# A change to a kernel

A Trainium2 kernel in raw Bass. Each change is traced through the code before it is run; then its result is given, and at the end why.

## The inputs

The reference program's inputs, by name, type and shape:

~~~text
x: float32 [16, 256, 128]
ctx_1024: float32 [16, 64, 128]
itok_BxS2_0_99: int32 [16, 64]
mask_1x1xSxS2_if1: int32 [1, 1, 256, 64]
mask_Bx1xSxS2_ff1: float32 [16, 1, 256, 64]
L0_xattn_Wq: float32 [128, 128]
L0_xattn_Wk: float32 [128, 128]
L0_xattn_Wv: float32 [128, 128]
L0_xattn_Wo: float32 [128, 128]
L0_xattn_bo: float32 [128]
L0_ffn_ln_g: float32 [128]
L0_ffn_ln_b: float32 [128]
L0_ffn_aw1: float32 [128, 512]
L0_ffn_ab1: float32 [512]
L0_ffn_aw2: float32 [512, 128]
L0_ffn_ab2: float32 [128]
L0_ffn_gate_w: float32 [128, 6]
L0_ffn_gate_b: float32 [6]
L0_ffn_ew1: float32 [6, 128, 256]
L0_ffn_eb1: float32 [6, 256]
L0_ffn_ew2: float32 [6, 256, 128]
L0_ffn_eb2: float32 [6, 128]
L0_ffn_gens: float32 [4, 128, 128]
L0_ffn_gc_w: float32 [256, 1]
L0_ffn_gc_b: float32 [1]
L1_xattn_Wq: float32 [128, 128]
L1_xattn_bq: float32 [128]
L1_xattn_Wk: float32 [128, 128]
L1_xattn_bk: float32 [128]
L1_xattn_Wv: float32 [128, 128]
L1_xattn_bv: float32 [128]
L1_xattn_Wo: float32 [128, 128]
L1_xattn_bo: float32 [128]
L1_ffn_Wg: float32 [128, 16]
L1_ffn_W1: float32 [16, 128, 256]
L1_ffn_b1: float32 [16, 256]
L1_ffn_W2: float32 [16, 256, 128]
L1_ffn_b2: float32 [16, 128]
L2_xattn_wq: float32 [128, 128]
L2_xattn_bq: float32 [128]
L2_xattn_wk: float32 [128, 128]
L2_xattn_bk: float32 [128]
L2_xattn_wv: float32 [128, 128]
L2_xattn_bv: float32 [128]
L2_xattn_wo: float32 [128, 128]
L2_xattn_bo: float32 [128]
L2_ffn_q_node_w: float32 [15, 128]
L2_ffn_q_node_b: float32 [15]
L2_ffn_q_w1: float32 [16, 128, 64]
L2_ffn_q_b1: float32 [16, 64]
L2_ffn_q_w2: float32 [16, 64, 128]
L2_ffn_q_b2: float32 [16, 128]
L2_ffn_k_node_w: float32 [15, 128]
L2_ffn_k_node_b: float32 [15]
L2_ffn_k_w1: float32 [16, 128, 64]
L2_ffn_k_b1: float32 [16, 64]
L2_ffn_k_w2: float32 [16, 64, 128]
L2_ffn_k_b2: float32 [16, 128]
L2_ffn_v_node_w: float32 [15, 128]
L2_ffn_v_node_b: float32 [15]
L2_ffn_v_w1: float32 [16, 128, 64]
L2_ffn_v_b1: float32 [16, 64]
L2_ffn_v_w2: float32 [16, 64, 128]
L2_ffn_v_b2: float32 [16, 128]
L3_xattn_Wq: float32 [16, 128, 8]
L3_xattn_bq: float32 [16, 8]
L3_xattn_Wk: float32 [16, 128, 8]
L3_xattn_bk: float32 [16, 8]
L3_xattn_Wv: float32 [16, 128, 8]
L3_xattn_bv: float32 [16, 8]
L3_xattn_Wo: float32 [128, 128]
L3_xattn_bo: float32 [128]
L3_ffn_weight_int8: int8 [128, 128]
L3_ffn_weight_scale: float32 [128, 1]
L3_ffn_bias: float32 [128]
~~~

## The kernel

This version passes the check below. Parts that the changes do not touch are left out, as marked.

~~~python
from contextlib import ExitStack
import concourse.bass as bass
from concourse import mybir
F32 = mybir.dt.float32
F32R = mybir.dt.float32r
BF16 = mybir.dt.bfloat16
I32 = mybir.dt.int32
I8 = mybir.dt.int8
ALU = mybir.AluOpType
ACT = mybir.ActivationFunctionType
AX = mybir.AxisListType
P = 128
B, S, SK = 16, 256, 64
T = B * S // P
TB = S // P
H, HD = 16, 8
CH = H * SK // P
VW = 2 * HD + 2
HR = P // 4
NH, NQ = H // 4, 4
# ... lines 21 to 32 left out
    def __call__(self, ins, base=0):
# ... lines 34 to 39 left out
class Core:
    def __init__(self, nc, ctx, A, layouts):
        self.nc, self.ctx, self.A, self.lay = nc, ctx, A, layouts
        self.X = self.sb("X", [P, T, P])
        self.MV = self.sb("MV", [P, T, 2])
        self.RS = self.sb("RS", [P, T])
        self.RR = self.sb("RR", [P, T])
        self.pack = {}
    def sb(self, name, shape, dt=F32):
        return self.ctx.enter_context(self.nc.sbuf_tensor(name, shape, dt))
# ... lines 50 to 64 left out
    def sb(self, name, shape, dt=F32):
        return self.stack.enter_context(self.nc.sbuf_tensor(f"{self.name}_{name}", shape, dt))
# ... lines 67 to 83 left out
def token_scales(core, st, var, out, tag, at=slice(0, T)):
# ... lines 85 to 91 left out
    def on_vector(dve):
        dve.tensor_scalar(ve[:, at], var[:, at], EPS, None, ALU.add).then_inc(s_ve, 1)
        dve.wait_ge(s_sd, 1)
        link = Chain(dve, s_own)
        link(dve.reciprocal(out[:, at], sd[:, at]))
# ... lines 97 to 101 left out
DONE = T - 4
READY, LATE = slice(0, DONE), slice(DONE, T)
# ... lines 104 to 108 left out
def prep_parts(core, L, key_mask, st, pk, pv, between=None, on_act=2):
# ... lines 110 to 128 left out
    def on_scalar(act):
        for n in range(2):
            for g in range(NQ):
                act.wait_ge(s_k, NQ * n + g + 1)
                act.activation(KS[0:3 * HR, g, 512 * n:512 * n + 512], pk[g % 2][0:3 * HR, :], ACT.Identity,
                               bias=w("bk3")[0:3 * HR, g:g + 1]).then_inc(s_kt, 1)
# ... lines 135 to 169 left out
def prep_mha(core, L, key_mask, statistics=False):
    with Stage(core, f"prep{L}") as st:
# ... lines 172 to 174 left out
        if statistics:
            bn, s_bn = st.sb("bn", [P, GT * NG // 2, 6]), st.sem("bn")
            def between(dve, n):
                q, late = divmod(n, 2)
                if late:
                    dve.wait_ge(s_bn, q + 1)
                    for t in range(GT * q, GT * q + GT):
                        dve.bn_aggr(core.MV[:, t, :], bn[:, t, :])
# ... lines 183 to 208 left out
    sb = lambda name, shape, dt=F32: stack.enter_context(core.nc.sbuf_tensor(f"{name}{L}", shape, dt))
# ... lines 210 to 217 left out
        link = Chain(dve, s_own)
# ... lines 219 to 227 left out
class Rotations:
# ... lines 229 to 232 left out
    def __init__(self, core, st, rising, falling, third, fourth, parts):
# ... lines 234 to 244 left out
        self.s_pe, self.s_dve, self.s_own = ([st.sem(f"rot_{n}{h}") for h in range(2)] for n in ("pe", "dve", "own"))
# ... lines 246 to 294 left out
    def on_scalar(self, act, k):
# ... lines 296 to 298 left out
        act.activation(out, self.gens, ACT.Copy, scale=2.0 ** -SQUARINGS / (TAYLOR - k)).then_inc(self.s_part, 1)
# ... lines 300 to 342 left out
def mha(core, L, mask=None, key_mask=False, gather=False):
    X, MV, RS = core.X, core.MV, core.RS
# ... lines 345 to 351 left out
    QB, KB, QT = 3, 4, 4
    QS = QT * P
    SC = HD ** -0.5
    with Stage(core, f"mha{L}") as st:
# ... lines 356 to 363 left out
        PT = [core.XH[:, 16 * u:16 * u + 16, :].rearrange("p (c t) d -> p c (t d)", c=CH) for u in range(2)]
# ... lines 365 to 372 left out
        NB = st.sb("NB", [P, T])
# ... lines 374 to 398 left out
        names = "nb xh bo k xTp xT qp qh q S nm nh nx nTp nT ST G P O OT V rc at aTp aT Y X bn msk zt one zero qw mw ve sd rs gx gbn aggr".split()
# ... lines 400 to 403 left out
        if key_mask:
            rot = Rotations(core, st, pST[:].rearrange("p c s -> p (c s)"), pS[:].rearrange("p h k -> p (h k)"),
                            pQ[:], pST[:].rearrange("p c s -> p (c s)")[:, 0:512], core.XH[:].rearrange("p t d -> p (t d)"))
# ... lines 407 to 451 left out
        def _(pe):
# ... lines 453 to 519 left out
            def output(t):
# ... lines 521 to 523 left out
                pe.matmul(pY, aT[t % 2][:], w("wo"), start=True, stop=True).then_inc(s["Y"], 1)
# ... lines 525 to 554 left out
        def _(act):
# ... lines 556 to 559 left out
            def normalise(t):
                if t % QT == 0:
                    need(act, s["xTp"], quad(t))
                if t in first_of:
                    act.wait_ge(s["nb"], first_of[t])
                act.activation(xh[:, t % QT, :], X[:, t, :], ACT.Identity, bias=NB[:, t:t + 1], scale=RS[:, t:t + 1]).then_inc(s["xh"], 1)
# ... lines 566 to 569 left out
            def q_evac(q):
                act.wait_ge(s["qp"], q + 1)
                need(act, s["qw"], LW * q)
                act.activation(qh[:], pQ[:], ACT.Identity, bias=w("bq")).then_inc(s["qh"], 1)
# ... lines 574 to 577 left out
            def exponentials(b, i):
# ... lines 579 to 588 left out
                act.activation(PT[b % PB][:, CU * i:CU * i + CU, :], pST[:], ACT.Exp, scale=SC).then_inc(s["P"], 1)
# ... lines 590 to 593 left out
            def heads_T(t):
                act.wait_ge(s["aTp"], t + 1)
                need(act, s["Y"], t - 1)
# ... lines 597 to 606 left out
            for t in range(FIRST, LAST):
# ... lines 608 to 623 left out
                if t == T + 7 or (key_mask and t == T + 8):
                    act.wait_ge(s["ve"], len(groups) + t - T - 6)
                    act.activation(sd[:, READY], ve[:, READY], ACT.Sqrt).then_inc(s["sd"], 1)
# ... lines 627 to 630 left out
        def _(pool):
            def gathers(q):
                need(pool, s_g[q % 4], 16 * QT * (q // 4))
                for t in range(QT * q, QT * q + QT):
                    pool.indirect_dma_start(core.XH[:, t, :], None, core.ys[:, :], bass.IndirectOffsetOnAxis(ap=core.slots[:, t:t + 1], axis=0),
# ... lines 636 to 672 left out
        def _(dve):
            def pipeline(masked):
# ... lines 675 to 713 left out
                for t in range(FIRST, LAST):
# ... lines 715 to 718 left out
                    if live(t - HT):
                        r = t - HT
                        dve.wait_ge(s["V"], r + 1)
                        dve.reciprocal(rc[r % 2][:], pVc[:, :, 2 * HD:VW]).then_inc(s["rc"], 1)
# ... lines 723 to 730 left out
                    if live(t - HT - 1):
                        x = t - HT - 1
                        dve.wait_ge(s["Y"], x + 1)
                        dve.wait_ge(s["bo"], x // TB + 1)
                        dve.tensor_tensor(X[:, x, :], pY, X[:, x, :], ALU.add).then_inc(s["X"], 1)
# ... lines 736 to 744 left out
                    if live(t - HT - 1):
                        dve.wait_ge(s["bn"], x + 1)
                        ins = dve.bn_aggr(MV[:, x, :], bn[x % 2][:])
                        if x == DONE - 1:
                            ins.then_inc(s["aggr"], 1)
                    if t == T + 7:
                        dve.wait_ge(s["aggr"], 1)
                        dve.tensor_scalar(ve[:, READY], MV[:, READY, 1], EPS, None, ALU.add).then_inc(s["ve"], 1)
                    if t == T + 8:
                        refined(len(groups) + 1, RS[:, READY])
                        if key_mask:
                            rs_link(dve.tensor_tensor(NB[:, READY], MV[:, READY, 1], RS[:, READY], ALU.mult))
                            rs_link(dve.tensor_tensor(NB[:, READY], NB[:, READY], RS[:, READY], ALU.mult))
                            dve.tensor_scalar(ve[:, READY], NB[:, READY], EPS, None, ALU.add).then_inc(s["ve"], 1)
                    if key_mask and t == T + 9:
                        refined(len(groups) + 2, core.RR[:, READY])
                        dve.tensor_tensor(core.RR[:, READY], core.RR[:, READY], RS[:, READY], ALU.mult)
# ... lines 762 to 764 left out
            def arrive(q):
                n = q if gather else q - NG // 2
                need(dve, s["gbn"], n)
                if gather:
                    dve.wait_ge(s_g[q % 4], 16 * QT * (q // 4 + 1))
                    x4 = X[:, QT * q:QT * q + QT, :]
                    dve.tensor_tensor(x4, x4, core.XH[:, QT * q:QT * q + QT, :], ALU.add).then_inc(s["gx"], 1)
# ... lines 772 to 778 left out
                for j in range(QT):
                    ins = dve.bn_aggr(MV[:, QT * q + j, :], gbn[:, j, :])
                rs_link(ins)
            def refined(k, out):
                at = READY
                dve.wait_ge(s["sd"], k)
                rs_link(dve.reciprocal(out, sd[:, at]))
# ... lines 786 to 789 left out
            def scales(k):
                lo, hi = groups[k]
                at = slice(QT * lo, QT * hi)
                dve.tensor_scalar(ve[:, at], MV[:, at, 1], EPS, None, ALU.add).then_inc(s["ve"], 1)
                dve.wait_ge(s["sd"], k + 1)
                rs_link(dve.reciprocal(RS[:, at], sd[:, at]))
                rs_link(dve.tensor_tensor(nt[:, at], ve[:, at], RS[:, at], ALU.mult))
                rs_link(dve.tensor_tensor(nt[:, at], nt[:, at], RS[:, at], ALU.mult))
                rs_link(dve.tensor_scalar(nt[:, at], nt[:, at], -0.5, 1.5, ALU.mult, ALU.add))
                rs_link(dve.tensor_tensor(RS[:, at], RS[:, at], nt[:, at], ALU.mult))
                dve.scalar_tensor_tensor(NB[:, at], MV[:, at, 0], -1.0, RS[:, at], ALU.mult, ALU.mult).then_inc(s["nb"], 1)
# ... lines 801 to 833 left out
def prep_top(core):
    w = lambda n: core.w("top", n)
    with Stage(core, "ptop") as st:
# ... lines 837 to 852 left out
        def _(act):
            for n in range(2):
                act.wait_ge(s_k, 2 * n + 1)
                act.activation(core.KT[1][:, 512 * n:512 * n + 512], pk[:, n, :], ACT.Identity, bias=w("bk"))
                act.wait_ge(s_k, 2 * n + 2)
                src = pv[:, n, :].rearrange("p (b k) -> p b k", k=SK)
                for r in range(2):
                    ins = act.activation(VT[:, 8 * n:8 * n + 8, r, :], src, ACT.Identity, bias=w("bv"))
# ... lines 861 to 864 left out
def attention_top(core):
    X, MV, RS = core.X, core.MV, core.RS
# ... lines 867 to 869 left out
    with Stage(core, "top") as st:
        two = lambda name, shape: [st.sb(f"{name}{u}", shape) for u in range(2)]
        xh, xT, qT = two("xh", [P, TB, P]), two("xT", [P, S]), two("qT", [P, S])
# ... lines 873 to 882 left out
        names = "xh bo xTp xT qp q S sc top nm P pk PTp PT Y X bn own zero tick".split()
        s = {n: st.sem(n) for n in names}
        rs_act, rs_dve = token_scales(core, st, MV[:, :, 1], RS[:], "a")
        blk = st.block()
        @blk.tensor
        def _(pe):
# ... lines 889 to 897 left out
            def scores(b, u):
                need(pe, s["q"], b + 1)
                need(pe, s["sc"], b - 1)
                for j in range(TB):
                    ins = pe.matmul(pS[u][:, SK * j:SK * j + SK], qT[u][:, P * j:P * j + P],
                                    core.KT[1][:, bass.ds(SK * b, SK)], start=True, stop=True)
                ins.then_inc(s["S"], 1)
            def slot(b, u):
# ... lines 906 to 911 left out
                if live(b - 1):
# ... lines 913 to 916 left out
                    ins.then_inc(s["Y"], 1)
# ... lines 918 to 927 left out
        def _(act):
# ... lines 929 to 932 left out
            def q_evac(b, u):
                need(act, s["qp"], b + 1)
                need(act, s["S"], b - 1)
                act.activation(qT[u][:], pQ[:, 0:S], ACT.Identity, bias=w("bq")).then_inc(s["q"], 1)
            def slot(b, u):
                if live(b - 1):
                    need(act, s["PTp"], b)
                    need(act, s["Y"], b - 2)
                    act.activation(PT[1 - u][:], pT[:, 0:S], ACT.Copy).then_inc(s["PT"], 1)
                if live(b):
                    need(act, s["nm"], b + 1)
                    need(act, s["pk"], b - 1)
                    for j in range(TB):
                        ins = act.activation(pr[u][:, j, :], sc[u][:, j, :], ACT.Exp, bias=nm[u][:, j:j + 1])
# ... lines 947 to 950 left out
            rs_act(act)
# ... lines 952 to 956 left out
        def _(pool):
            def slot(b):
                need(pool, s["xh"], b + 1)
                xs = X[:, bass.ds(TB * b, TB), :]
                pool.tensor_tensor(xs, xs, w("bo").rearrange("p (t d) -> p t d", t=TB), ALU.add).then_inc(s["bo"], 1)
# ... lines 962 to 964 left out
        def _(dve):
            OWN = TB * 2 * (TOP // R8)
            def normalise(b, u, tiles=range(TB)):
                if 0 in tiles:
                    need(dve, s["xTp"], b - 1)
                for j in tiles:
                    t = TB * b + j
                    ins = dve.tensor_scalar(xh[u][:, j, :], X[:, t, :], MV[:, t, 0:1], RS[:, bass.ds(t, 1)], ALU.subtract, ALU.mult)
                if TB - 1 in tiles:
                    ins.then_inc(s["xh"], 1)
            def scaled(b, u):
                need(dve, s["S"], b + 1)
                need(dve, s["P"], b - 1)
                dve.tensor_scalar(sc[u][:], pS[u][:, 0:TB * SK].rearrange("p (t k) -> p t k", t=TB), float(P) ** -0.5, None,
                                  ALU.mult).then_inc(s["sc"], 1)
            def best8(b, u, r):
                if r == 0:
                    need_apart(dve, s["sc"], b + 1, s["tick"])
                else:
                    need_apart(dve, s["own"], OWN * b + 2 * TB * r, s["tick"])
                for j in range(TB):
                    dve.max(m8[u][:, j, r, :], (sc if r == 0 else wk)[u][:, j, :]).then_inc(s["own"], 1)
            def mark8(b, u, r):
                need_apart(dve, s["own"], OWN * b + 2 * TB * r + TB, s["tick"])
                if r == 0:
                    dve.tensor_scalar(nm[u][:], m8[u][:, :, 0, 0], -1.0, None, ALU.mult).then_inc(s["nm"], 1)
                for j in range(TB):
                    dve.match_replace(wk[u][:, j, :], m8[u][:, j, r, :], (sc if r == 0 else wk)[u][:, j, :], MARK).then_inc(s["own"], 1)
            def keep(b, u):
                need_apart(dve, s["own"], OWN * b + OWN, s["tick"])
# ... lines 995 to 1001 left out
                dve.reciprocal(rc[u][:], sm[u][:]).then_inc(s["top"], 1)
            def final(b, u, step):
                if step == 0:
                    need(dve, s["Y"], b + 1)
                    need(dve, s["bo"], b + 1)
                    need(dve, s["top"], b + 1)
                    for j in range(TB):
                        t = TB * b + j
                        ins = dve.scalar_tensor_tensor(X[:, t, :], pY[:, P * j:P * j + P], rc[u][:, j:j + 1], X[:, t, :], ALU.mult, ALU.add)
                    ins.then_inc(s["X"], 1)
                if step == 1:
                    need_apart(dve, s["X"], b + 1, s["tick"])
                    for j in range(TB):
                        ins = dve.bn_stats(bn[:, j, :], X[:, TB * b + j, :])
                    ins.then_inc(s["bn"], 1)
                if step == 2:
                    need_apart(dve, s["bn"], 2 * b + 1, s["tick"])
                    for j in range(TB):
                        ins = dve.bn_aggr(mv[:, j, :], bn[:, j, :])
                    ins.then_inc(s["bn"], 1)
                if step == 3:
                    need(dve, s["bn"], 2 * b + 2)
                    dve.tensor_scalar(MV[:, bass.ds(TB * b, TB), :], mv[:], 1.0, None, ALU.mult)
            def slot(b, u):
                if live(b):
                    scaled(b, u)
                for r in range(TOP // R8):
                    if live(b - 2) and r < 2:
                        final(b - 2, u, 2 * r)
                    if live(b):
                        best8(b, u, r)
                    if live(b - 2) and r < 2:
                        final(b - 2, u, 2 * r + 1)
# ... lines 1035 to 1047 left out
GT = 4
NG = T // GT
# ... lines 1050 to 1059 left out
def ffn_moe_rotated(core):
    X, MV, RS = core.X, core.MV, core.RS
# ... lines 1062 to 1064 left out
    with Stage(core, "ffn0") as st:
# ... lines 1066 to 1087 left out
        names = ("xn xhp xr xTp xT hi xs lg wt wTp wT in0 acc H h O cmb ab D pab z gt xf own df th z2 own2 own3 vv tick").split()
        s = {n: st.sem(n) for n in names}
        rs_act, rs_dve = token_scales(core, st, MV[:, :, 1], RS[:], "a", LATE)
# ... lines 1091 to 1097 left out
        def _(pe):
# ... lines 1099 to 1121 left out
            def up(g, u, p):
                if p == 0:
                    need(pe, s["xs"], g + 1)
# ... lines 1125 to 1171 left out
        def _(act):
            def x_evac(g, u):
                need(act, s["xTp"], g + 1)
                need(act, s["H"], 2 * NP * (g - 1))
                act.activation(xT[u][:], pX[:], ACT.Identity, bias=w("ln_b"), scale=w("ln_g")).then_inc(s["xT"], 1)
            def tanh_half(g):
                need(act, s["df"], g + 1)
                act.activation(sm[:, 5, :], sm[:, 4, :], ACT.Tanh, scale=0.5).then_inc(s["th"], 1)
# ... lines 1180 to 1186 left out
            def gate(g):
                need(act, s["z"], g + 1)
                act.activation(gz[:, 0, :], zz[:, 0, :], ACT.Tanh, scale=0.5).then_inc(s["gt"], 1)
            def group(g, u):
                for p in range(NP):
                    for c in range(2):
# ... lines 1193 to 1196 left out
                        act.activation(hid[p % 2][:, c, :], pH[c][:], ACT.Gelu, bias=b).then_inc(s["h"], 1)
# ... lines 1198 to 1214 left out
            rs_act(act)
# ... lines 1216 to 1236 left out
        def _(dve):
            GATE = 16
            def normalise(g, u):
                need(dve, s["xTp"], g - 1)
                need(dve, s["xr"], g - 1)
                for j in range(GT):
                    t = GT * g + j
                    ins = dve.tensor_scalar(xn[u][:, j, :], X[:, t, :], MV[:, t, 0:1], RR[:, bass.ds(t, 1)], ALU.subtract, ALU.mult)
                ins.then_inc(s["xn"], 1)
                for j in range(GT):
                    t = GT * g + j
                    ins = dve.tensor_scalar(xh[u][:, j, :], X[:, t, :], MV[:, t, 0:1], RS[:, bass.ds(t, 1)], ALU.subtract, ALU.mult)
                ins.then_inc(s["xhp"], 1)
            def split(g, u):
                need(dve, s["xT"], g + 1)
                need(dve, s["H"], 2 * NP * (g - 1))
                dve.tensor_copy(xTh[u][:], xT[u][:]).then_inc(s["hi"], 1)
                need(dve, s["hi"], g + 1)
                dve.tensor_tensor(xTl[u][:], xT[u][:], xTh[u][:], ALU.subtract).then_inc(s["xs"], 1)
            def gating(g, u, part):
                n = [(0, 7, 12)[part]]
                def link(ins):
                    n[0] += 1
                    ins.then_inc(s["own"], 1)
                    dve.wait_ge(s["own"], GATE * g + n[0])
# ... lines 1262 to 1313 left out
            def final(g, u):
                need(dve, s["gt"], g + 1)
                dve.tensor_scalar(gz[:, 1, :], gz[:, 0, :], 0.5, 0.5, ALU.mult, ALU.add).then_inc(s["own3"], 1)
                need(dve, s["own3"], g * 3 + 1)
                need(dve, s["D"], g + 1)
                need(dve, s["pab"], g + 1)
                for j in range(GT):
                    t = GT * g + j
                    ins = dve.scalar_tensor_tensor(X[:, t, :], acc[u][:, j, :], gz[:, 1, j:j + 1], X[:, t, :], ALU.mult, ALU.add)
                ins.then_inc(s["xf"], 1)
                need_apart(dve, s["xf"], g + 1, s["tick"])
                for j in range(GT):
                    ins = dve.bn_stats(bn[:, j, :], X[:, GT * g + j, :])
                ins.then_inc(s["own3"], 1)
                need_apart(dve, s["own3"], g * 3 + 2, s["tick"])
                for j in range(GT):
                    ins = dve.bn_aggr(mv[:, j, :], bn[:, j, :])
                ins.then_inc(s["own3"], 1)
                need(dve, s["own3"], g * 3 + 3)
                dve.tensor_scalar(MV[:, bass.ds(GT * g, GT), :], mv[:], 1.0, None, ALU.mult)
            def group(g, u):
# ... lines 1335 to 1337 left out
                for p in range(NE):
# ... lines 1339 to 1341 left out
                    if more(g):
                        if p == 1:
                            normalise(g + 1, 1 - u)
                        if p == 3:
                            split(g + 1, 1 - u)
                        if p >= 3:
                            gating(g + 1, 1 - u, p - 3)
                if past:
                    final(g - 1, 1 - u)
            normalise(0, 0)
            split(0, 0)
            rs_dve(dve)
            dve.tensor_tensor(v2[:, LATE], MV[:, LATE, 1], RS[:, LATE], ALU.mult).then_inc(s["vv"], 1)
            dve.wait_ge(s["vv"], 1)
            dve.tensor_tensor(v2[:, LATE], v2[:, LATE], RS[:, LATE], ALU.mult).then_inc(s["vv"], 1)
            dve.wait_ge(s["vv"], 2)
            rr_dve(dve)
            dve.tensor_tensor(RR[:, LATE], RR[:, LATE], RS[:, LATE], ALU.mult).then_inc(s["vv"], 1)
# ... lines 1360 to 1365 left out
            final(NG - 1, 1)
N1, H1 = 16, 256
CAP = -(-5 * T * P // (4 * N1))
# ... lines 1369 to 1371 left out
def route_top1(core, masks):
    X, MV, RS = core.X, core.MV, core.RS
# ... lines 1374 to 1377 left out
    with Stage(core, "route") as st:
        XH = core.XH
# ... lines 1380 to 1396 left out
        names = "xh xTp xT L own cnt tot thr dx ex mvp MTp rowsp dgr eqr ca prf zst sl zfill high piece t1 t2 t3 bw mix0 mix1".split()
        s = {n: st.sem(n) for n in names}
        s["scat"] = core.gpsimd_dma_sem("scattered")
        rs_act, rs_dve = token_scales(core, st, MV[:, :, 1], RS[:], "a")
# ... lines 1401 to 1411 left out
        def _(pe):
            def turn(g):
# ... lines 1414 to 1416 left out
                for j in range(GT):
                    ins = pe.transpose(pX[g % 2][:, P * j:P * j + P], XH[:, GT * g + j, :], ident)
# ... lines 1419 to 1450 left out
        def _(act):
            rs_act(act)
# ... lines 1453 to 1465 left out
            for n, rows in enumerate(MIXR):
# ... lines 1467 to 1473 left out
                act.activation(t3[q, :], t1[q, :], ACT.Identity, scale=core.w("tree", "part")[q, 0:1]).then_inc(s["t3"], 1)
            prep[1](act)
        @blk.vector
        def _(dve):
            link = Chain(dve, s["own"])
# ... lines 1479 to 1482 left out
            for g in range(NG):
                for t in range(GT * g, GT * g + GT):
                    ins = dve.tensor_scalar(XH[:, t, :], X[:, t, :], MV[:, t, 0:1], RS[:, t:t + 1], ALU.subtract, ALU.mult)
# ... lines 1486 to 1493 left out
            link(dve.reciprocal(vv[:], sm[:]))
# ... lines 1495 to 1529 left out
            def search(k):
# ... lines 1531 to 1535 left out
                dve.tensor_scalar(cand[:, 0:1], thr[:, 0:1], ge[:, 0:1], w("pow2")[:, bass.ds(k + 1, 1)], ALU.add, ALU.add).then_inc(s["own"], 1)
                dve.tensor_scalar(thr[:, 0:1], thr[:, 0:1], ge[:, 0:1], None, ALU.add).then_inc(s["thr"], 1)
                dve.wait_ge(s["own"], own0 + k + 1)
# ... lines 1539 to 1545 left out
            dve.tensor_scalar(dg[:, 0:N1], ident[0:N1, 0:N1], thr[0:N1, 0:1], None, ALU.mult).then_inc(s["own"], 1)
            link.n += 1
            dve.wait_ge(s["own"], link.n)
# ... lines 1549 to 1585 left out
        def _(sp):
# ... lines 1587 to 1593 left out
            for q in range(ZF):
                n = N1 * CAP // P // ZF
                sp.dma_start(core.xs[P * n * q:P * n * (q + 1), :].rearrange("(q p) d -> p q d", p=P),
# ... lines 1597 to 1605 left out
        def _(pool):
            pool.wait_ge(s["sl"], 1)
            pool.wait_ge(s["zfill"], 16 * ZF)
            for t in range(T):
                pool.indirect_dma_start(core.xs[:, :], bass.IndirectOffsetOnAxis(ap=slots[:, t:t + 1], axis=0), XH[:, t, :], None,
                                        bounds_check=N1 * CAP - 1, oob_is_err=False).then_inc(s["scat"], 16)
            pool.wait_ge(s["scat"], 16 * T)
def run_experts(core):
    X, MV = core.X, core.MV
# ... lines 1615 to 1618 left out
    with Stage(core, "exp") as st:
# ... lines 1620 to 1626 left out
        names = "xTp xT H h Yp Y b2".split()
# ... lines 1628 to 1632 left out
        def _(sp):
            for e in range(N1):
                v = e % XB
                need(sp, s["xTp"], e - XB + 1)
                sp.dma_start(xe[v][:, 0:2, :], core.xs[CAP * e:CAP * e + FULL, :].rearrange("(t p) d -> p t d", t=2)).then_inc(s_ld[v], 16)
                sp.dma_start(xe[v][0:CAP - FULL, 2, :], core.xs[CAP * e + FULL:CAP * e + CAP, :]).then_inc(s_ld[v], 16)
# ... lines 1639 to 1641 left out
        def _(pe):
# ... lines 1643 to 1653 left out
            def down(e):
                pe.wait_ge(s["h"], 2 * e + 2)
                need(pe, s["Y"], e - 1)
# ... lines 1657 to 1669 left out
        def _(act):
            for e in range(N1):
                for c in range(2):
                    act.wait_ge(s["H"], 2 * e + c + 1)
                    need(act, s["Yp"], e - 1)
                    act.activation(hid[e % 2][:, c, :], pH[2 * (e % 2) + c][:, 0:CAP], ACT.Gelu_apprx_tanh,
                                   bias=w("b1")[:, 2 * e + c:2 * e + c + 1]).then_inc(s["h"], 1)
        @blk.vector
        def _(dve):
# ... lines 1679 to 1682 left out
            def rows_out(e):
# ... lines 1684 to 1688 left out
                ins.then_inc(s["Y"], 1)
# ... lines 1690 to 1698 left out
        def _(pool):
            for e in range(N1):
                u = e % 2
                pool.wait_ge(s["Y"], e + 1)
# ... lines 1703 to 1706 left out
NT, LW, NLEAF = 3, 64, 16
# ... lines 1708 to 1712 left out
GT_P = GT * P
def tree_buffers(core, stack):
    sb = lambda name, shape, dt: stack.enter_context(core.nc.sbuf_tensor(name, shape, dt))
# ... lines 1716 to 1718 left out
def attention_trees(core):
    X, MV, RS = core.X, core.MV, core.RS
# ... lines 1721 to 1723 left out
    with Stage(core, "tree") as st:
# ... lines 1725 to 1733 left out
        qT, kT, vv = two("qT", [P, GT_P]), two("kT", [P, GT_P]), two("vv", [P, GT_P])
# ... lines 1735 to 1741 left out
        names = "xh xTp xT xs np own oh ohp sel zero H h lo c Y y vTp v S nm mx P PTp PT O rc X bn mv tick".split()
        s = {n: st.sem(n) for n in names}
        rs_act, rs_dve = token_scales(core, st, MV[:, :, 1], RS[:], "a", LATE)
# ... lines 1745 to 1747 left out
        def _(pe):
# ... lines 1749 to 1768 left out
            def hidden(g, u, k):
                m = STEPS * g + k
                p, c = divmod(k, NCH)
                if k == 0:
                    need(pe, s["xs"], g + 1)
# ... lines 1774 to 1780 left out
            def out(g, u, k):
# ... lines 1782 to 1793 left out
                if c == NCH - 1:
                    pe.matmul(bank[:], b2, sel[u][:, p, :], start=False, stop=True).then_inc(s["Y"], 1)
# ... lines 1796 to 1801 left out
            def scores(g, u, j):
# ... lines 1803 to 1806 left out
                pe.matmul(pS[:, 0:S], qT[u][:, P * j:P * j + P], kT[u][:, b0:b0 + S], start=True, stop=True).then_inc(s["S"], 1)
# ... lines 1808 to 1861 left out
        def _(act):
# ... lines 1863 to 1867 left out
            def x_evac(g, u):
                need(act, s["xTp"], g + 1)
                need(act, s["xs"], g)
                act.activation(xT[:], pX[:], ACT.Copy).then_inc(s["xT"], 1)
            def out(g, u, p):
                need(act, s["Y"], NT * g + p + 1)
# ... lines 1874 to 1877 left out
                act.activation((qT[u], kT[u], vT)[p][:], pY[(u + p) % 2][:], ACT.Copy).then_inc(s["y"], 1)
            def attention(g, u, k):
# ... lines 1880 to 1882 left out
                for j in range(GT):
                    t = GT * g + j
                    if k == 3 * j + 2:
# ... lines 1886 to 1888 left out
                        act.activation(pr[j % 2][:], pS[:, 0:S], ACT.Exp, bias=nm[j % 2][:, 0:1], scale=SC,
# ... lines 1890 to 1905 left out
            rs_act(act)
# ... lines 1907 to 1912 left out
        def _(dve):
            def normalise(g, u):
                need(dve, s["xTp"], g)
                for j in range(GT):
                    t = GT * g + j
                    ins = dve.tensor_scalar(xh[:, j, :], X[:, t, :], MV[:, t, 0:1], RS[:, bass.ds(t, 1)], ALU.subtract, ALU.mult)
                ins.then_inc(s["xh"], 1)
            LINKS = 5
            def route(g, u, step):
                def link(n, ins):
                    ins.then_inc(s["own"], 1)
                    need(dve, s["own"], LINKS * g + n)
# ... lines 1925 to 1927 left out
                if step == 1:
                    dve.tensor_tensor(xTl[u][:], xT[:], xTh[u][:], ALU.subtract).then_inc(s["xs"], 1)
                if step == 2:
                    need(dve, s["np"], g + 1)
                    nb = w("node_b").rearrange("p (n l) -> p n l", l=NLEAF).unsqueeze(1).to_broadcast([P, GT, NT, NLEAF])
                    link(2, dve.tensor_tensor(zs[:].rearrange("p (t n) l -> p t n l", n=NT),
                                              pX[:, 0:GT * NT * NLEAF].rearrange("p (t n l) -> p t n l", n=NT, l=NLEAF), nb, ALU.add))
                    dve.tensor_scalar(go[:, :, :, 1], zs[:], 0.0, None, ALU.is_ge)
                    link(3, dve.tensor_scalar(go[:, :, :, 0], zs[:], 0.0, None, ALU.is_lt))
                if step == 3:
                    link(4, dve.tensor_tensor(r2[:], go[:, :, 1:3, :], go[:, :, 0, :].unsqueeze(3).to_broadcast([P, GT * NT, 2, 2]), ALU.mult))
                    r2f = r2[:].rearrange("p t a b -> p t (a b)")
                    link(5, dve.tensor_tensor(r3[:], go[:, :, 3:7, :], r2f.unsqueeze(3).to_broadcast([P, GT * NT, 4, 2]), ALU.mult))
                    r3f = r3[:].rearrange("p t a b -> p t (a b)")
                    dve.tensor_tensor(r4[:], go[:, :, 7:15, :], r3f.unsqueeze(3).to_broadcast([P, GT * NT, 8, 2]), ALU.mult).then_inc(s["zero"], 1)
                if step == 4:
                    need(dve, s["zero"], g + 2)
                    need(dve, s["ohp"], 2 * g)
                    r4f = r4[:].rearrange("p t a b -> p t (a b)")
                    for j in range(GT):
                        leaves = r4f[:, NT * j:NT * j + NT, :].unsqueeze(2).to_broadcast([P, NT, 4, NLEAF])
                        ins = dve.tensor_copy(oh[:, j, 0:NT, :, :], leaves)
                    ins.then_inc(s["oh"], 1)
                if step in (5, 6):
                    n = step - 5
                    need(dve, s["ohp"], 2 * g + n + 1)
                    for p in ((0, 1), (2,))[n]:
                        dve.tensor_scalar(sel[u][:, p, :], pX[:], w("part")[:, 3:4], w("part")[:, 4 + p % 2:5 + p % 2],
                                          ALU.subtract, ALU.mult).then_inc(s["sel"], 1)
            def low(g, u, k):
                m = STEPS * g + k
                need(dve, s["h"], m + 1)
                dve.scalar_tensor_tensor(hl[k % 2][:], pH[k % 2][:], 0.0, hh[k % 2][:], ALU.max, ALU.subtract).then_inc(s["lo"], 1)
            def shift(g, u, j):
                t = GT * g + j
                need(dve, s["S"], t + 1)
                need(dve, s["P"], t - 1)
                dve.tensor_reduce(nm[j % 2][:], pS[:, 0:S], AX.X, ALU.max, negate=True).then_inc(s["mx"], 1)
                need(dve, s["mx"], t + 1)
                dve.tensor_scalar(nm[j % 2][:], nm[j % 2][:], SC, None, ALU.mult).then_inc(s["nm"], 1)
            def final(g, u, j):
                t = GT * g + j
                need(dve, s["P"], t + 1)
                dve.reciprocal(rc[j % 2][:], sm[j % 2][:]).then_inc(s["rc"], 1)
                need(dve, s["rc"], t + 1)
                need(dve, s["O"], t + 1)
                dve.scalar_tensor_tensor(X[:, t, :], pO[:, 0:P], rc[j % 2][:, 0:1], X[:, t, :], ALU.mult, ALU.add).then_inc(s["X"], 1)
            def statistics(g, u, j):
                t = GT * g + j
                need_apart(dve, s["X"], t + 1, s["tick"])
                dve.bn_stats(bn[j % 2][:], X[:, t, :]).then_inc(s["bn"], 1)
                need_apart(dve, s["bn"], t + 1, s["tick"])
                dve.bn_aggr(mv[j % 2][:], bn[j % 2][:]).then_inc(s["mv"], 1)
                need(dve, s["mv"], t + 1)
                dve.tensor_scalar(MV[:, t, :], mv[j % 2][:], 1.0, None, ALU.mult)
            def attention(g, u, k):
                for j in range(GT):
                    if k == 3 * j + 1:
                        shift(g, u, j)
                    if k == 3 * j + 6:
                        final(g, u, j)
                    if k == 3 * j + 8:
                        statistics(g, u, j)
            def group(g, u):
                for k in range(STEPS):
                    low(g, u, k)
                    if past(g):
                        attention(g - 1, 1 - u, k)
                    if more(g):
                        if k == 12:
                            normalise(g + 1, 1 - u)
                        if 15 <= k < 22:
                            route(g + 1, 1 - u, k - 15)
            normalise(0, 0)
            dve.memset(oh[:], 0.0).then_inc(s["zero"], 1)
            rs_dve(dve)
            for step in range(7):
                route(0, 0, step)
            group_slots(dve, group)
            for k in range(STEPS):
                attention(NG - 1, 1, k)
MAGIC = 1.5 * 2.0 ** 23
def quantised_linear(core):
    X, MV, RS, XH = core.X, core.MV, core.RS, core.XH
    ident = core.w("ctx", "ident")
    w = lambda n: core.w("q8", n)
    with Stage(core, "q8") as st:
        two = lambda name, shape, dt=F32: [st.sb(f"{name}{u}", shape, dt) for u in range(2)]
# ... lines 2016 to 2026 stand in the diff
        @blk.tensor
        def _(pe):
            pe.wait_ge(s["amx"], 1)
            pe.transpose(pA[:, 0:P], amr[:], ident).then_inc(s["amt"], 1)
            pe.wait_ge(s["am1"], 1)
            pe.matmul(pB[:, 0:1], one[:], xs[0:1, 0:1], start=True, stop=True).then_inc(s["xsp"], 1)
            pe.wait_ge(s["w8"], 2)
            def turn(g):
                pe.wait_ge(s["xq"], g + 1)
                if g >= 2:
                    pe.wait_ge(s["qT"], g - 1)
                for j in range(GT):
                    ins = pe.transpose(pT[g % 2][:, P * j:P * j + P], XQ[:, GT * g + j, :], idb[:])
                ins.then_inc(s["qTp"], 1)
            turn(0)
            for g in range(NG):
                if g + 1 < NG:
                    turn(g + 1)
                pe.wait_ge(s["qT"], g + 1)
                if g >= 2:
                    pe.wait_ge(s["o"], g - 1)
                for j in range(GT):
                    ins = pe.matmul(pY[g % 2][:, P * j:P * j + P], qT[g % 2][:, P * j:P * j + P], W8[:], start=True, stop=True)
# ... lines 2050 to 2059 stand in the diff
                act.activation(qT[g % 2][:], pT[g % 2][:, 0:GT_P], ACT.Copy).then_inc(s["qT"], 1)
        @blk.gpsimd
# ... lines 2062 to 2067 stand in the diff
        def _(dve):
# ... lines 2069 to 2082 stand in the diff
            dve.wait_ge(s["amt"], 1)
# ... lines 2084 to 2093 stand in the diff
                dve.wait_ge(s["Y"], g + 1)
                yv = pY[g % 2][:].rearrange("p (t d) -> p t d", t=GT)
                dve.scalar_tensor_tensor(yo[g % 2][:], yv, xs[:, 1:2], w("wscale").unsqueeze(1).to_broadcast([P, GT, P]),
                                         ALU.mult, ALU.mult).then_inc(s["o"], 1)
                dve.wait_ge(s["o"], g + 1)
                dve.wait_ge(s["out"], g + 1)
                x4 = X[:, GT * g:GT * g + GT, :]
                dve.tensor_tensor(x4, x4, yo[g % 2][:], ALU.add).then_inc(s["b"], 1)
        @blk.sync
        def _(sp):
            for g in range(NG):
                sp.wait_ge(s["b"], NG + g + 1)
                sp.dma_start(core.A["out"].rearrange("(t p) d -> p t d", p=P)[:, GT * g:GT * g + GT, :],
                             X[:, GT * g:GT * g + GT, :]).then_inc(core.stored, 16)
            sp.wait_ge(core.stored, 16 * NG)
PACKS = ("ctx", "top", "route", "mha2", "tree", "mha3", "q8")
def tiles(a, n=T):
    return a.rearrange("(t p) d -> p t d", t=n)
def place(core, stack, names):
    for name in names:
        width = max(hi for _, hi, _ in core.lay[name].values())
        core.pack[name] = stack.enter_context(core.nc.sbuf_tensor("w_" + name, [P, width], F32))
def load_later(core, sp):
    A = core.A
    core.loads = 0
    def later(to, src):
        sp.dma_start(to, src).then_inc(core.loaded, 16)
        core.loads += 1
    sp.dma_start(core.pack["rot"][:], A["rot"]).then_inc(core.fold_loaded, 16)
    for name in ("ffn0",) + PACKS[1:]:
        later(core.pack[name][:], A[name])
    later(core.W8i[:], A["W8"])
    later(core.raw2[:], tiles(A["mask2"], TB))
def load(core):
    A = core.A
    KS, VB = core.KS[0], core.VB[0]
    last = stack_rows(True)[1]
    with Stage(core, "load") as st:
        s_first, s_z = st.sem("first"), st.sem("z")
        blk = st.block()
        @blk.sync
        def _(sp):
            for name in ("ctx", "mha0"):
                sp.dma_start(core.pack[name][:], A[name]).then_inc(s_first, 16)
            sp.dma_start(core.itok[:], A["itok"].to_broadcast([P, B * SK])).then_inc(s_first, 16)
            for q in range(NG):
                sp.dma_start(core.X[:, GT * q:GT * q + GT, :], tiles(A["x"])[:, GT * q:GT * q + GT, :]).then_inc(core.x_loaded[q], 16)
                if q == NG // 2 - 1:
                    sp.dma_start(core.pack["rotg"][:], A["rotg"]).then_inc(core.generators_loaded, 16)
        @blk.vector
        def _(dve):
            dve.memset(KS[3 * HR:last, :, :].bitcast(F32), 1.0)
            dve.memset(VB[:], 0.0).then_inc(s_z, 1)
            dve.wait_ge(s_z, 1)
            for h in range(2):
                dve.memset(VB[64 * h:64 * h + 64, :, :, 2 * HD + h:2 * HD + h + 1], 1.0)
            dve.wait_ge(s_first, 48)
            dve.tensor_scalar(core.keep[:], core.itok[:], 0.0, None, ALU.not_equal)
def four_layers(nc, A, layouts):
    with ExitStack() as ctx:
        core = Core(nc, ctx, A, layouts)
        core.loaded = ctx.enter_context(nc.semaphore("loaded"))
        core.generators_loaded = ctx.enter_context(nc.semaphore("generators_loaded"))
        core.fold_loaded = ctx.enter_context(nc.semaphore("fold_loaded"))
        core.mask3_loaded = ctx.enter_context(nc.semaphore("mask3_loaded"))
        core.stored = ctx.enter_context(nc.semaphore("stored"))
        core.x_loaded = [ctx.enter_context(nc.semaphore(f"x_loaded{q}")) for q in range(NG)]
        core.KT, core.KS, core.VB = {}, {}, {}
        core.XH = core.sb("XH", [P, T, P])
        place(core, ctx, PACKS)
        core.W8i = core.sb("W8i", [P, P // 4], I32)
        core.raw2, core.raw3 = core.sb("raw2", [P, TB, SK], I32), core.sb("raw3", [P, T, SK])
        core.slots = core.sb("slots", [P, T], I32)
        core.xs = nc.dram_tensor("slots_in", [N1 * CAP, P], F32, kind="Internal").ap()
        core.qd = nc.dram_tensor("queries", [2, NG, P, GT * P], F32, kind="Internal").ap()
        core.md = nc.dram_tensor("shifts", [B, 2 * H, S], F32, kind="Internal").ap()
        core.ys = nc.dram_tensor("slots_out", [N1 * CAP, P], F32, kind="Internal").ap()
        sb = lambda stack, name, shape, dt=F32: stack.enter_context(nc.sbuf_tensor(name, shape, dt))
        def attention_buffers(L, stack):
            core.KS[L], core.VB[L] = sb(stack, f"KS{L}", [P, NQ, B * SK], F32R), sb(stack, f"VB{L}", [P, B, CH, VW])
        with ExitStack() as layer0:
            core.W2R, core.b2R = sb(layer0, "W2R", [P, 2 * NE * P]), sb(layer0, "b2R", [NE, P])
            core.up_h, core.up_l = (sb(layer0, n, [P, (NE + 2) * EH], F32R) for n in ("up_h", "up_l"))
            place(core, layer0, ["ffn0"])
            with ExitStack() as early:
                place(core, early, ["mha0", "rotg", "rot"])
                core.itok = sb(early, "itok", [P, B * SK], I32)
                core.keep = sb(early, "keep", [P, B * SK])
                attention_buffers(0, early)
                load(core)
                prep_mha(core, 0, True, statistics=True)
# ... lines 2185 to 2211 left out
def packs(I):
# ... lines 2213 to 2226 left out
    def heads(first):
        own = (pidx[:, None] % HR // HD == np.arange(NH)[None]).astype(np.float32)
        own[3 * HR:first] = 1.0
        own[first:] = (pidx[first:, None] - first) % NH == np.arange(NH)[None]
        return own
# ... lines 2232 to 2271 left out
    for b1, b2 in zip(trees("b1"), trees("b2")):
        own = np.where(chosen, b1.reshape(1, -1), np.float32(0))
        first = np.concatenate([np.where(chosen, np.float32(BIG), np.float32(0)), np.zeros((NLEAF, P), np.float32)], 1)
        mixes.append(np.concatenate([first] + 3 * [np.concatenate([own, b2], 1)]))
# ... lines 2276 to 2284 left out
    out["q8"] = [("wscale", row(I["L3_ffn_weight_scale"])), ("bias", row(I["L3_ffn_bias"]))]
# ... lines 2286 to 2316 left out
~~~

## The check

Each version is built for the chip and then run in the instruction-level simulator with its race detector on. The run must end, and the outputs must be finite and agree with the reference within bounds. A version can fail by a data race, a semaphore race, a deadlock, NaN or inf, wrong values, a read of memory that it has not written, or a refusal by the build. The simulator fills memory that was never written with NaN and refuses most reads of bytes that still belong to an earlier tile.

## Change 1, to the kernel above

~~~diff
--- before.py
+++ after.py
@@ -2016,11 +2016,12 @@
         W8, idb = st.sb("W8", [P, P], BF16), st.sb("idb", [P, P], BF16)
         XQ = st.sb("XQ", [P, T, P], BF16)
         qT, yo = two("qT", [P, GT_P], BF16), two("yo", [P, GT, P])
+        NB, magic = st.sb("NB", [P, T]), st.sb("magic", [P, 1])
         am, amr, one, xs = st.sb("am", [P, NG]), st.sb("amr", [P, P]), st.sb("one", [1, P]), st.sb("xs", [P, 2])
         pA, pB = st.ps("pA", [P, 512]), st.ps("pB", [P, 512])
         pT = [st.ps(f"pT{u}", [P, 1024], BF16) for u in range(2)]
         pY = [st.ps(f"pY{u}", [P, 512]) for u in range(2)]
-        names = "w8 own amx amt am1 xsp xq qTp qT Y o b out".split()
+        names = "w8 own amx amt am1 xsp xq qTp qT Y o b out nb an inv q1".split()
         s = {n: st.sem(n) for n in names}
         rs_act, rs_dve = token_scales(core, st, MV[:, :, 1], RS[:], "a", LATE)
         blk = st.block()
@@ -2050,10 +2051,24 @@
                 ins.then_inc(s["Y"], 1)
         @blk.scalar
         def _(act):
-            rs_act(act)
             act.activation(W8[:], core.W8i[:].bitcast(I8), ACT.Copy).then_inc(s["w8"], 1)
             act.activation(idb[:], ident, ACT.Copy).then_inc(s["w8"], 1)
+            act.wait_ge(s["nb"], 1)
+            for g in range(NG - 1):
+                for j in (2, 3):
+                    t = GT * g + j
+                    ins = act.activation(XH[:, t, :], X[:, t, :], ACT.Identity, bias=NB[:, t:t + 1], scale=RS[:, t:t + 1])
+                ins.then_inc(s["an"], 1)
+            rs_act(act)
+            def scaled(g):
+                x4 = XH[:, GT * g:GT * g + GT, :]
+                act.activation(x4, x4, ACT.Identity, bias=magic[:], scale=xs[:, 0:1]).then_inc(s["q1"], 1)
+            act.wait_ge(s["inv"], 1)
+            scaled(0)
+            scaled(1)
             for g in range(NG):
+                if g + 2 < NG:
+                    scaled(g + 2)
                 act.wait_ge(s["qTp"], g + 1)
                 if g >= 2:
                     act.wait_ge(s["Y"], g - 1)
@@ -2062,6 +2077,7 @@
         def _(pool):
             for g in range(NG):
                 pool.wait_ge(s["b"], g + 1)
+                pool.wait_ge(s["an"], min(g + 1, NG - 1))
                 x4 = X[:, GT * g:GT * g + GT, :]
                 pool.tensor_tensor(x4, x4, w("bias").unsqueeze(1).to_broadcast([P, GT, P]), ALU.add).then_inc(s["out"], 1)
         @blk.vector
@@ -2069,14 +2085,17 @@
             link = Chain(dve, s["own"])
             dve.memset(one[:], 1.0)
             dve.memset(amr[:], 0.0)
+            dve.memset(magic[:], MAGIC)
+            dve.scalar_tensor_tensor(NB[:, READY], MV[:, READY, 0], -1.0, RS[:, READY], ALU.mult, ALU.mult).then_inc(s["nb"], 1)
             for g in range(NG):
                 if g == NG - 1:
                     rs_dve(dve)
-                for j in range(GT):
+                for j in range(GT if g == NG - 1 else 2):
                     t = GT * g + j
                     ins = dve.tensor_scalar(XH[:, t, :], X[:, t, :], MV[:, t, 0:1], RS[:, t:t + 1], ALU.subtract, ALU.mult)
                 ins.then_inc(s["b"], 1)
                 dve.wait_ge(s["b"], g + 1)
+                dve.wait_ge(s["an"], min(g + 1, NG - 1))
                 ins = dve.tensor_reduce(am[:, g:g + 1], XH[:, GT * g:GT * g + GT, :], AX.XY, ALU.max, apply_absolute_value=True)
             link(ins)
             dve.tensor_reduce(amr[:, 0:1], am[:], AX.X, ALU.max).then_inc(s["amx"], 1)
@@ -2084,10 +2103,10 @@
             dve.tensor_reduce(xs[0:1, 0:1], pA[0:1, 0:P], AX.X, ALU.max).then_inc(s["am1"], 1)
             dve.wait_ge(s["xsp"], 1)
             link(dve.tensor_scalar(xs[:, 1:2], pB[:, 0:1], 1.0 / 127.0, EPS, ALU.mult, ALU.max))
-            link(dve.reciprocal(xs[:, 0:1], xs[:, 1:2]))
+            dve.reciprocal(xs[:, 0:1], xs[:, 1:2]).then_inc(s["inv"], 1)
             for g in range(NG):
                 x4 = XH[:, GT * g:GT * g + GT, :]
-                link(dve.tensor_scalar(x4, x4, xs[:, 0:1], MAGIC, ALU.mult, ALU.add))
+                dve.wait_ge(s["q1"], g + 1)
                 link(dve.tensor_scalar(x4, x4, MAGIC, 127.0, ALU.subtract, ALU.min))
                 dve.tensor_scalar(XQ[:, GT * g:GT * g + GT, :], x4, -128.0, None, ALU.max).then_inc(s["xq"], 1)
             for g in range(NG):
~~~

### Trace

1. The hunks, in order.
 - Buffers and names: adds q8 tiles `NB` [P,32] and `magic` [P,1], and semaphores `nb`, `an`, `inv`, `q1`.
 - Scalar queue: `rs_act(act)` moves behind the two copies, a `nb` wait and seven groups of two activations into `XH` (with `an`). It then adds `scaled(g)`, which rewrites `XH` group g in place from `magic` and `xs[:, 0:1]` and increments `q1`. Groups 0 and 1 come up front, and group g+2 comes inside the evacuation loop.
 - Pool queue: adds a wait on `an` before the `X` update.
 - Vector queue, first part: adds the `magic` memset and the `NB` write with `nb`; normalises two tiles per group instead of four, except in the last group; adds a wait on `an` before the reduction.
 - Vector queue, second part: the reciprocal increments `inv` in place of a `link`, and the multiply-add by `MAGIC` gives way to a wait on `q1`.

2. Sizes. T = 16*256/128 = 32, GT = 4, NG = 8, DONE = 28, so READY is tiles 0..27 and LATE is 28..31. `NB` is 128 bytes per partition and `magic` is 4, so growth is small and no space sum is needed. If Stage names are prefixed as in `f"{self.name}_{name}"`, `NB` does not clash with the mha one.

3. Does the scalar queue read `NB` or `RS` before they are written? The vector queue writes `NB[:, READY]` and increments `nb`; the scalar queue runs `act.wait_ge(s["nb"], 1)`. The loop covers g = 0..6 with j = 2, 3, so t runs from 2 to 27, all inside READY. `RS[:, READY]` comes from the preceding mha stage (`refined(len(groups) + 1, RS[:, READY])`). Every column read has a writer.

4. Could the moved `rs_act` block `rs_dve`? The vector queue enters `rs_dve` at g = 7, after waits on `an` up to min(7, 7) = 7. Those increments depend only on `nb`, which the vector queue raised beforehand. The scalar queue gives all seven, then reaches `rs_act`, whose partner on the vector queue is then running. No cycle exists here.

5. Does the pool overwrite `X` under a scalar read? For g = 0 the pool waits for b >= 1 (vector read of tiles 0, 1) and an >= 1 (scalar read of tiles 2, 3). For g = 3 it needs 4 and 4. For g = 7 it needs b >= 8 and an >= 7, and all four tiles of that group are read by the vector queue alone. The pair of waits closes it.

6. Reduction: group g reads all four `XH` tiles after b >= g+1 and an >= g+1. At g = 7 all four were written by the vector queue under b >= 8. Both writers are covered.

7. `inv`: the reciprocal writes `xs[:, 0:1]` and the scalar queue waits for inv >= 1. PE's read of `xs[0:1, 0:1]` ended at `xsp`, on which the vector queue waited. The `magic` memset was issued on the vector queue long before, ahead of linked instructions with waits. Operands of `scaled` are fp32 SBUF with [P,1] bias and scale, which the Trainium skill lists for ACTIVATE as `func(scale * in + bias)`. Adding `MAGIC` on ScalarE rounds once into fp32 instead of possibly twice, so only isolated near-ties could change. These are legal and ordered.

8. Does the new dependence of the vector queue on the scalar queue close a loop? The lines are:
 - vector, first loop: `dve.wait_ge(s["q1"], g + 1)`, then `xq`, for g = 0..7;
 - vector, second loop: `dve.wait_ge(s["Y"], g + 1)` and then the `o` increment, reached only after the first loop ends;
 - PE: `if g >= 2: pe.wait_ge(s["o"], g - 1)` before the matmuls of group g;
 - scalar: `scaled(g + 2)`, `act.wait_ge(s["qTp"], g + 1)`, `if g >= 2: act.wait_ge(s["Y"], g - 1)`, then `qT`.

9. First trips. `scaled(0)` and `scaled(1)` give q1 = 2. Scalar trip 0 adds `scaled(2)`, so q1 = 3; it waits for qTp >= 1, which `turn(0)` gives, and qT becomes 1. Meanwhile the vector queue has raised xq to 3. PE trip 0 runs `turn(1)`, sees qT >= 1, and Y becomes 1. Scalar trip 1: q1 = 4, qTp >= 2, qT = 2. PE trip 1 runs `turn(2)`, sees qT >= 2, and Y becomes 2.

10. Middle trips. Scalar trip 2: q1 = 5, qTp >= 3, Y >= 1, qT = 3. PE trip 2 runs `turn(3)` (xq >= 4 and qT >= 2 hold), so qTp = 4. It sees qT >= 3 and then waits for o >= 1. Scalar trip 3: q1 = 6, qTp >= 4 holds, Y >= 2 holds, qT = 4. Scalar trip 4: `scaled(6)` gives q1 = 7, then it waits for qTp >= 5.

11. Who gives qTp = 5? That is `turn(4)`, in PE trip 3, behind PE trip 2's wait for o >= 1. Who gives o = 1? It is the vector queue's second loop, behind its first loop. That loop at g = 7 waits for q1 >= 8. Who gives q1 = 8? It is `scaled(7)`, at the start of scalar trip 5, behind trip 4. So the scalar queue waits on PE, PE on the vector queue, and the vector queue on the scalar queue.

12. Could any lines between the loops change this? The diff prints the header of the vector queue's second loop right after the `xq` line, and the `o` increment stands in that second loop. The scalar lines around `qTp`, `Y` and `qT` are printed as well. Before the change the first vector loop needed nothing from the scalar queue, so `o` could always follow. In the new order `scaled(g + 2)` runs only two groups ahead, while the vector queue needs all eight before its first `o`.

13. Weighing. Steps 3 to 7 close with waits in place. Steps 9 to 11 end in a stop that does not depend on timing: PE at o >= 1, scalar at qTp >= 5, vector at q1 >= 8 with q1 = 7. Nothing earlier in the stage looks faulty, so the forecast is a run that never ends.

Verdict before the run: it deadlocks (chance of passing: 3 in 100).

### Result

The version deadlocked.

~~~text
DeadlockException: Deadlock detected!
simulate(): machine quiescent with 16 timeline(s) still parked — deadlock:
  Core 0: ACT waits for PE, PE waits for DVE, DVE waits for ACT.
  The program has branches, so an instruction said to be still to come may never run.
  Core 0: ACT is stuck at I-24366 (EventSemaphore, just before kernel.py:2075): q8_qTp (Sem189) is 4 and must be >= 5. PE I-24277 (Matmult, kernel.py:2040) would add 1, but comes 8 instructions after I-24268, where PE is stuck; 3 more instructions would add to it.
  Core 0: PE is stuck at I-24268 (Matmult, kernel.py:2050): q8_o (Sem192) is 0 and must be >= 1. DVE I-24505 (TensorScalarPtr, kernel.py:2115) would add 1, but comes 2 instructions after I
~~~

## Trying a fix

Step 11 found this fault: ACT at `q8_qTp` 4 of 5 is scalar trip 4, and PE at `q8_o` 0 of 1 is trip 2. The message is cut before the vector queue's own line; q1 = 7 of 8 comes from the trace. A lead of three issues `scaled(7)` before that wait.

~~~diff
--- before.py
+++ after.py
@@ -2067,7 +2067,8 @@
             scaled(0)
             scaled(1)
+            scaled(2)
             for g in range(NG):
-                if g + 2 < NG:
-                    scaled(g + 2)
+                if g + 3 < NG:
+                    scaled(g + 3)
                 act.wait_ge(s["qTp"], g + 1)
                 if g >= 2:
~~~

Scalar trip 3 needs only qTp >= 4 and Y >= 2, both given before PE waits for `o`. Trip 4 then opens with `scaled(7)`, so q1 reaches 8, the first vector loop ends and `o` can follow. The lead has no slack, but the order does not depend on timing. No space or semaphore is added. What remains is a hidden race on `XH` or a rounding difference near ties, neither of which the stopped run judged in full. Chance of passing: 88 in 100.

The patched version passed the check.

The run confirms that a lead of three breaks the cycle, and that the rest of the stage then passes the race detector and the value bounds; it was not run on a chip. The patch cures the fault and keeps the change. Each of the first five evacuations now stands behind one more `scaled` call, and the lead has no margin. Issuing all eight calls before the evacuation loop would also do, at the price of that interleaving.

## Why change 1 failed

In-order queues may wait on one another only if each awaited increment can be issued before the waits that depend on it. Before the change the first vector loop waited on no ACT semaphore, so `o` could always follow. A chip would hang too: the Trainium skill's overview says that engines synchronize only through semaphores, and its page on debugging hangs lists unsatisfiable waits as a cause.

The trace in hindsight. Steps 8 to 11 decided it, by the true cause; the passing run, which altered only the lead, bears them out.

Step 4's "its partner on the vector queue is then running" rests on the partly left-out `token_scales`, and step 3's source for `RS[:, READY]` on the partly left-out `refined`. The failing run got past both places. The patched version keeps the same `an`, `nb` and `inv` waits and passed, so steps 3 to 7 meet no objection from the checker.

To carry over. When part of an in-place pass moves to another engine that issues it a few groups ahead, count how many groups the engine that reads the results consumes before its first release to the engines further down. Compare that with the number of groups that the issuing engine can issue before its first wait that needs this release: the lookahead plus the trips whose issues come before that wait. Here the need is eight; trips 0 to 4 make their issues, so a lead of two gives seven and a lead of three gives eight.
